# A change to a kernel

A Trainium2 kernel in raw Bass. Each change is traced through the code before it is run; then its result is given, and at the end why.

## The inputs

From the reference program:

~~~python
kernel_name = 'mk_sandwich_d1_jaxref_r4_3a0c24'
~~~

The reference program's inputs, by name, type and shape:

~~~text
L0_attn_x: float32 [16, 1024, 256]
L0_attn_Wq: float32 [256, 256]
L0_attn_Wk: float32 [256, 256]
L0_attn_Wv: float32 [256, 256]
L0_attn_Wo: float32 [256, 256]
L0_attn_lambda_q1: float32 [8]
L0_attn_lambda_k1: float32 [8]
L0_attn_lambda_q2: float32 [8]
L0_attn_lambda_k2: float32 [8]
L0_attn_subln_g: float32 [16]
L0_ffn_gate_w: float32 [32, 256]
L0_ffn_gate_b: float32 [32]
L0_ffn_w1: float32 [32, 257, 1024]
L0_ffn_w2: float32 [32, 1025, 256]
~~~

## The kernel

This version passes the check below. Parts that the changes do not touch are left out, as marked.

~~~python
import math
from contextlib import ExitStack
import numpy as np
import concourse.bass as bass
from concourse import mybir
F32 = mybir.dt.float32
BF16 = mybir.dt.bfloat16
ALU = mybir.AluOpType
ACT = mybir.ActivationFunctionType
AX = mybir.AxisListType
P = 128
S, D = 1024, 256
HEADS, HD = 16, 8
QKH = 2 * HEADS
VD = 2 * HD
EXPERTS, HIDDEN, TOPK = 32, 1024, 8
TILES = S // P
KC = D // P
HALF = S // 2
PARTS = 3
PAIR = 2
STACK_BUFS = 4
QUAD = 4
PRODUCTS = 6 * HD
SCORE_ROW, TRY_ROW = 0, 64
LAMBDA_INIT = 0.8 - 0.6 * math.exp(-0.3 * 12)
SCALE = HD ** -0.5
# ... lines 28 to 30 left out
def stack_loads(queue, q_scr, k_scr, first_head, q_stack, k_stack, loaded):
    heads_q = q_scr[bass.ds(first_head, QUAD)].rearrange("h r d s -> (r d) h s")
    heads_k = k_scr[bass.ds(first_head, QUAD)].rearrange("h r d s -> (r d) h s")
    for first_row in (SCORE_ROW, TRY_ROW):
        row = first_row
        for parts in (3, 2, 1):
            rows = parts * HD
            queue.dma_start(q_stack[row:row + rows].rearrange("r pair c s -> r (pair c) s"),
                            heads_q[0:rows]).then_inc(loaded, 16)
            row += rows
        row = first_row
        for part, copies in enumerate((3, 2, 1)):
            for _ in range(copies):
                queue.dma_start(k_stack[row:row + HD].rearrange("r pair c s -> r (pair c) s"),
# ... lines 45 to 50 stand in the diff
class Build:
    def __init__(self, nc, io, batches, ctx):
        self.nc, self.io, self.B = nc, io, batches
        def shared(name, shape):
            return ctx.enter_context(nc.sbuf_tensor(name, shape, F32))
        self.ident = shared("ident", [P, P])
        self.wo_in, self.gain = shared("wo_in", [P, KC, D]), shared("gain", [P, 1])
# ... lines 58 to 63 stand in the diff
        self.q_scr = scratch("q_parts", (b * QKH, PARTS, HD, S), BF16)
        self.k_scr = scratch("k_parts", (b * QKH, PARTS, HD, S), BF16)
        self.v_scr = scratch("v_tiles", (b * HEADS, P, VD * TILES), F32)
        self.max_scr = scratch("max_parts", (b * QKH // 2, PARTS, 2, S), BF16)
        self.attn_scr = scratch("attention", (b * D, S), F32)
        self.x1_scr = scratch("x1", (b * S, D), F32)
        self.pick_scr = scratch("picked", (b * EXPERTS, S), F32)
        self.o_scr = scratch("expert_out", (b * EXPERTS, D), F32)
    def project(self):
        nc, io, B = self.nc, self.io, self.B
        CHUNKS = 2 * KC
        RING = CHUNKS
        pairs = B // 2
        with ExitStack() as ctx:
            def sb(name, shape, dt=F32):
                return ctx.enter_context(nc.sbuf_tensor("pr_" + name, shape, dt))
            def sem(name):
                return ctx.enter_context(nc.semaphore("pr_" + name))
# ... lines 82 to 85 left out
            minus_half = sb("minus_half", [P, TILES])
# ... lines 87 to 89 left out
            neg_mean, bias = sb("neg_mean", [P, TILES]), sb("bias", [P, TILES])
            xn = sb("xn", [P, TILES, D])
# ... lines 92 to 96 left out
            ps_t = ctx.enter_context(nc.psum_tensor("pr_ps_t", [P, 2, HALF], F32))
            ps_q = ctx.enter_context(nc.psum_tensor("pr_ps_q", [P, 2, S], F32))
            ps_v = ctx.enter_context(nc.psum_tensor("pr_ps_v", [P, 2, 2 * D], F32))
            const_loaded, later_loaded, pool_set = sem("const_loaded"), sem("later_loaded"), sem("pool_set")
            ones_set, stacks_loaded = sem("ones_set"), sem("stacks_loaded")
            x_loaded = [sem("x_loaded0"), sem("x_loaded1")]
            var_done, rstd_done, xn_ready = sem("var_done"), sem("rstd_done"), sem("xn_ready")
            t_done, t_copied = sem("t_done"), sem("t_copied")
            q_done = sem("q_done")
            v_done, v_copied = sem("v_done"), sem("v_copied")
            products_done, add_done, rest_done = sem("products_done"), sem("add_done"), sem("rest_done")
# ... lines 108 to 113 stand in the diff
            block = ctx.enter_context(nc.Block())
            def batches(eng, slot, drain):
                def pair(i, first, last):
                    for u in range(2):
                        for ch in range(CHUNKS):
                            slot(2 * i + u, i, u, ch, lambda lag: not first or CHUNKS * u + ch >= lag, not last or u == 0,
                                 not last)
                pair(0, True, pairs == 1)
                if pairs > 2:
                    with hinted(nc, eng, 1, pairs - 1) as i:
                        pair(i, False, False)
                if pairs > 1:
                    pair(pairs - 1, False, True)
                drain()
            @block.sync
            def _(sp):
# ... lines 130 to 154 left out
                def batch(n, u, more):
                    if more:
                        load(n + 3, 1 - u)
                    for ch in range(CHUNKS):
                        scr = self.q_scr if ch < KC else self.k_scr
                        sp.wait_ge(part3_done, CHUNKS * n + ch + 1 + 2)
                        dst = scr[bass.ds(n * QKH, QKH)]
                        side = slice(ch % KC * HALF_HD, (ch % KC + 1) * HALF_HD)
                        for r in range(PARTS):
                            sp.dma_start(dst[:, r, side], parts[:, ch, r, :]).then_inc(parts_stored[ch], 16)
                        if ch == 1:
                            sp.wait_ge(v_copied, CHUNKS * (n + 1) + 2)
# ... lines 167 to 169 left out
                if pairs > 2:
                    with hinted(nc, sp, 0, pairs - 2) as i:
                        for u in range(2):
# ... lines 173 to 184 stand in the diff
                    sp.wait_ge(v_stored[u], 16 * (pairs + 1))
            @block.gpsimd
            def _(pool):
                nc.gpsimd.memset(minus_half[:], -0.5).then_inc(pool_set, 1)
                nc.gpsimd.memset(ones[:], 1.0).then_inc(ones_set, 1)
                pool.wait_ge(pool_set, 1)
                pool.wait_ge(ones_set, 1)
                pool.sem_inc(part3_done, 2)
                def scale(m):
                    pool.wait_ge(var_done, m + 1)
                    if not (isinstance(m, int) and m == 0):
                        pool.sem_inc(pool_passed, 1)
                        pool.wait_ge(xn_ready, 2 * m)
                    nc.gpsimd.tensor_tensor(rstd[:], var[:], minus_half[:], ALU.pow).then_inc(pool_step, 1)
                    pool.wait_ge(pool_step, m + 1)
                    nc.gpsimd.tensor_tensor(bias[:], neg_mean[:], rstd[:], ALU.mult).then_inc(rstd_done, 1)
# ... lines 201 to 209 left out
                def slot(n, i, u, ch, has, more, more2):
# ... lines 211 to 217 left out
                def drain():
                    c = CHUNKS * B
                    add(c - 1, (c - 1) % RING)
                    for c in range(CHUNKS * B - 3, CHUNKS * B):
                        third_part(c, c % RING)
# ... lines 223 to 272 left out
                def drain():
                    c = CHUNKS * B
                    first_part(c - 1, B - 1, (c - 1) % RING)
                    second_part(c - 2, (c - 2) % RING)
                    second_part(c - 1, (c - 1) % RING)
# ... lines 278 to 283 left out
            def _(dve):
# ... lines 285 to 287 left out
                def statistics(m, i, u):
# ... lines 289 to 291 left out
                    for t in range(TILES):
                        last = nc.vector.bn_stats(stats[:, t], x_in[:, u, t])
# ... lines 294 to 298 left out
                    for t in range(TILES):
                        last = nc.vector.bn_aggr(mean_var[:, t], stats[:, t])
# ... lines 301 to 309 left out
                def slot(n, i, u, ch, has, more, more2):
# ... lines 311 to 314 left out
                    first, second = (from_odd[:, 0], from_odd[:, 1]) if ch % 2 else (rotated[:, ch // 2, 0],
# ... lines 316 to 318 left out
                    nc.vector.tensor_tensor(first, ps_q[:, ch % 2], (sin if ch % 2 else cos)[:], ALU.mult)
                    if ch % 2 == 0 and has(4):
                        dve.wait_ge(rest_done, c - 2 + 2)
                    nc.vector.tensor_tensor(second, ps_q[:, ch % 2], (cos if ch % 2 else sin)[:], ALU.mult).then_inc(
                        products_done, 1)
                    if has(2):
# ... lines 325 to 334 stand in the diff
                batches(dve, slot, drain)
            @block.tensor
            def _(pe):
                pe.sem_inc(v_done, 8)
                pe.wait_ge(const_loaded, 16 * CONSTS)
                def transposes(m, banks):
                    for j in banks:
                        if j % KC == 0:
                            pe.wait_ge(xn_ready, 2 * m + j // KC + 1)
                        pe.wait_ge(t_copied, 4 * m + j - 1 + 2)
                        for t in range(4):
                            last = nc.tensor.transpose(ps_t[:, j % 2, t * P:(t + 1) * P],
                                                       xn[:, 4 * (j // KC) + t, (j % KC) * P:(j % KC + 1) * P], ident[:])
                        last.then_inc(t_done, 1)
                def slot(n, i, u, ch, has, more, more2):
                    c = CHUNKS * n + ch
                    if ch == 0:
                        pe.wait_ge(t_copied, 4 * (n + 1) + 2)
                    pe.wait_ge(products_done, c - 1 + 2)
                    cols = slice((ch % KC) * P, (ch % KC + 1) * P)
                    for half in range(2):
                        for k in range(KC):
                            last = nc.tensor.matmul(
                                ps_q[:, ch % 2, half * HALF:(half + 1) * HALF], w[:, k, ch // KC, cols],
                                xn_t[:, u, k, half * HALF:(half + 1) * HALF], start=(k == 0), stop=(k == KC - 1))
                    last.then_inc(q_done, 1)
# ... lines 361 to 363 left out
                    for j in range(2):
                        t = 2 * ch + j
                        for k in range(KC):
                            last = nc.tensor.matmul(
# ... lines 368 to 375 stand in the diff
        BUFS = STACK_BUFS
        AHEAD = 1
# ... lines 378 to 384 left out
        TRIES = QUAD * TILES
        SIDE = TRIES // 2
        BLK = 32
        BLOCKS = HALF // BLK
        loops = quads // BUFS - 1
        PE_HEAD, ACT_HEAD, DVE_HEAD = 200, 144, 192
        with ExitStack() as ctx:
            def sb(name, shape, dt=F32):
                return ctx.enter_context(nc.sbuf_tensor("at_" + name, shape, dt))
            def sem(name):
                return ctx.enter_context(nc.semaphore("at_" + name))
# ... lines 396 to 402 stand in the diff
            crossed, crossed_t = sb("crossed", [P, HALF + BLK]), sb("crossed_t", [P, HALF + BLK])
            second, both = sb("second", [P, BLOCKS, VD]), sb("both", [P, BLOCKS])
# ... lines 405 to 407 left out
            sixteen_eps, minus_half = sb("sixteen_eps", [P, BLOCKS]), sb("minus_half", [P, BLOCKS])
            out = sb("out", [P, 2, HALF // 2])
            lam_in, lam_prod = sb("lam_in", [P, 4, HD]), sb("lam_prod", [P, 2, HD])
            lam_dot, lam_exp, neg_lam = sb("lam_dot", [P, 2]), sb("lam_exp", [P, 2]), sb("neg_lam", [P, 1])
            ps_e = ctx.enter_context(nc.psum_tensor("at_ps_e", [P, SLOTS, HALF], F32))
# ... lines 413 to 419 stand in the diff
            scores_done, exp_done, sums_done, sums_read = (sem("scores_done"), sem("exp_done"), sem("sums_done"),
                                                           sem("sums_read"))
            tries_done, max_done, max_turned, split_done = (sem("tries_done"), sem("max_done"), sem("max_turned"),
                                                            sem("split_done"))
            max_stored, attn_done, out_done = sem("max_stored"), sem("attn_done"), sem("out_done")
            out_stored, pool_step = [sem("out_stored0"), sem("out_stored1")], sem("pool_step")
            ONES = 6
            SPLIT_STEPS, FINISH_STEPS = 4, 11
# ... lines 428 to 433 left out
            def bank(u, j):
                at = HALVES * u + j
                return {BUFS * HALVES - 2: 0, BUFS * HALVES - 1: 2}.get(at, at % SLOTS)
# ... lines 437 to 439 left out
            def _(sp):
                for j, name in enumerate(("lambda_q1", "lambda_k1", "lambda_q2", "lambda_k2")):
                    sp.dma_start(lam_in[:, j], io[name].unsqueeze(0).to_broadcast([P, HD])).then_inc(lam_loaded, 16)
                def load_stacks(n, u):
                    stack_loads(sp, self.q_scr, self.k_scr, QUAD * n, q_stack[:, u], k_stack[:, u], stacks_loaded[u])
                def load_rows(n, u, c):
                    sp.wait_ge(split_done, 2 * n + c + 1)
                    maxima = self.max_scr[bass.ds(2 * n + c, 1)]
# ... lines 448 to 464 left out
                def store(n, u):
                    sp.wait_ge(out_done, n + 1)
                    for g in range(QUAD):
                        rows = self.attn_scr[bass.ds(2 * VD * n + VD * (g // 2), VD)]
# ... lines 469 to 476 left out
                def second_half(n, u, more, load):
# ... lines 478 to 480 left out
                    if load:
                        sp.wait_ge(scores_done, HALVES * (n + 1))
                        load_stacks(n + BUFS, u)
                sp.wait_ge(ones_set, ONES)
                for u in range(AHEAD):
# ... lines 486 to 491 stand in the diff
                        n = BUFS * i + u
                        second_half(n, u, True, True)
# ... lines 494 to 501 left out
                for u in range(2):
                    sp.wait_ge(out_stored[u], 16 * QUAD * (1 + quads // 2))
            @block.gpsimd
            def _(pool):
                nc.gpsimd.memset(v[:, :, :, 0:VD * TILES], 1.0).then_inc(ones_set, 1)
# ... lines 507 to 570 left out
                start, steps = 2 * AHEAD * SPLIT_STEPS, 2 * SPLIT_STEPS + FINISH_STEPS
# ... lines 572 to 578 left out
            def _(act):
# ... lines 580 to 583 left out
                def exponentials(n, u, first, end):
                    for j in range(first, end):
# ... lines 586 to 588 left out
                        nc.scalar.activation(e[:, j % E_BUFS], ps_e[:, bank(u, j)], ACT.Exp,
                                             scale=SCALE).then_inc(exp_done, 1)
                def copy_sums(n, c):
                    act.wait_ge(sums_done, GROUPS * n + TILES * (c + 1) + E_GROUPS)
                    act.wait_ge(crossed_done, 2 * n + 2)
                    nc.scalar.copy(sums[:, c], ps_o[:]).then_inc(sums_read, 1)
                def turn(n, u, last):
# ... lines 596 to 598 left out
                    if not last:
# ... lines 600 to 602 left out
                with hinted(nc, act, 0, loops, slot=ACT_HEAD) as i:
                    for u in range(BUFS):
                        turn(BUFS * i + u, u, False)
                for u in range(BUFS):
# ... lines 607 to 615 stand in the diff
                    dve.wait_ge(tries_done, TRIES * m + j + 1)
                    nc.vector.reduce_max(largest[:, u % 2, j // SIDE, j % SIDE:j % SIDE + 1], ps_m[:, j % 2], AX.X).then_inc(max_done, 1)
                def turn_maxima(m, u, c):
                    dve.wait_ge(max_done, TRIES * m + SIDE * (c + 1) + 2)
                    if not (isinstance(m, int) and m == 0 and c == 0):
                        dve.wait_ge(split_done, 2 * m + c)
                    nc.vector.transpose(largest_t[:], largest[:, u % 2, c]).then_inc(max_turned, 1)
# ... lines 623 to 625 left out
                def turn_out(n, u):
                    dve.wait_ge(attn_done, n + 1)
                    dve.wait_ge(out_stored[u % 2], 16 * QUAD * ((n + 2 - u % 2) // 2))
                    nc.vector.transpose(out[:, u % 2], attn_t[:].rearrange("p b s v -> p (b s v)")).then_inc(out_done, 1)
                def period(n, u, g, tries, rows=True, last_quad=True, this_quad=True):
                    if tries:
                        maximum(n + AHEAD, u + AHEAD, 2 * g)
                    if g == 0 and rows:
                        turn_maxima(n, u, 1)
                    if g == TILES and tries:
                        turn_maxima(n + 1, u + 1, 0)
                    if g == TURN_SUMS and last_quad:
                        turn_sums(n - 1)
                    if g == TURN_OUT and last_quad:
# ... lines 640 to 649 stand in the diff
                last.then_inc(lam_step, 1)
                dve.wait_ge(lam_step, 1)
                nc.vector.reduce_sum(lam_dot[:], lam_prod[:], AX.X).then_inc(lam_dots, 1)
                dve.wait_ge(lam_exps, 1)
                nc.vector.tensor_scalar(neg_lam[:], lam_exp[:, 1:2], lam_exp[:, 0:1], -LAMBDA_INIT, ALU.subtract,
                                        ALU.add).then_inc(lam_done, 1)
                for g in range(DVE_HEAD_PERIODS):
                    period(0, 0, g, True, rows=False, last_quad=False)
                def turn(n, u, tries, next_tries, rows):
                    for g in range(DVE_HEAD_PERIODS, GROUPS):
                        period(n, u, g, tries, rows)
                    for g in range(DVE_HEAD_PERIODS):
                        period(n + 1, u + 1, g, next_tries, rows)
                with hinted(nc, dve, 0, loops, slot=DVE_HEAD) as i:
                    for u in range(BUFS):
                        turn(BUFS * i + u, u, True, True, True)
                for u in range(BUFS):
                    turn(BUFS * loops + u, u, u < BUFS - AHEAD, u + 1 < BUFS - AHEAD, u < BUFS - AHEAD)
# ... lines 668 to 674 stand in the diff
                    rows = slice(SCORE_ROW, SCORE_ROW + PRODUCTS + PARTS)
                    pe.wait_ge(exp_done, HALVES * n + j + 1 - scores_since(u, j) + SLOTS)
                    nc.tensor.matmul(ps_e[:, bank(u, j)],
                                     k_stack[rows, u, pair, c, kt * P:(kt + 1) * P],
                                     q_stack[rows, u, pair, c, half * HALF:(half + 1) * HALF],
                                     start=True, stop=True, tile_position=(SCORE_ROW, 0)).then_inc(scores_done, 1)
                def weighted_sums(i, u, g, columns):
# ... lines 682 to 687 left out
                    if columns.start == 0:
                        pe.wait_ge(exp_done, HALVES * n + QUAD * (g + 1) + SLOTS)
                    first = (0 if c else VD * TILES) + kt
                    for tile in range(QUAD):
                        last = nc.tensor.matmul(
# ... lines 693 to 698 left out
                def attempt(m, u, j, half):
                    c, pair, t = j // SIDE, j % SIDE // TILES, j % TILES
                    rows = slice(TRY_ROW, TRY_ROW + PRODUCTS)
                    if half == 0:
                        pe.wait_ge(max_done, TRIES * m + j + 1)
                    last = nc.tensor.matmul(ps_m[:, j % 2, half * HALF:(half + 1) * HALF],
# ... lines 705 to 709 left out
                def period(i, u, g, tries, last_quad=True, this_quad=True):
# ... lines 711 to 714 left out
                    if g == 0 and tries:
                        pe.wait_ge(stacks_loaded[u2], 16 * STACK_DMAS * (i2 + 1))
                    for x in range(QUAD):
# ... lines 718 to 725 left out
                        if this_quad:
                            score(n, u, QUAD * g + x)
                        if tries:
# ... lines 729 to 735 stand in the diff
                    period(0, 0, g, True, last_quad=False)
                def turn(i, u, tries, next_tries, next_quad):
                    for g in range(HEAD, GROUPS):
# ... lines 739 to 741 left out
                with hinted(nc, pe, 0, loops, slot=PE_HEAD) as i:
# ... lines 743 to 746 left out
    def route(self):
        nc, io, B = self.nc, self.io, self.B
        merged_t = self.merged_t
        TURN = 4
        ROWS = PAIR * EXPERTS
        turns = B // TURN
        BANKS = TILES // 2
        SIDE = TILES // 2
        TRANSPOSES, MERGES = 4, 3
        TURN_USES = TURN * TRANSPOSES + 2 * MERGES
        with ExitStack() as ctx:
            def sb(name, shape, dt=F32):
                return ctx.enter_context(nc.sbuf_tensor("ro_" + name, shape, dt))
            def sem(name):
                return ctx.enter_context(nc.semaphore("ro_" + name))
            ident, wo_in, gain, gate_w, gate_b = self.ident, self.wo_in, self.gain, self.gate_w, self.gate_b
            wo = sb("wo", [P, KC, D])
            eps, minus_half, zeros = sb("eps", [P, TILES]), sb("minus_half", [P, TILES]), sb("zeros", [P, TILES])
            attn = sb("attn", [P, 2, KC, S])
            x_in = sb("x_in", [P, 2, TILES, D])
            y_stats, y_mv = sb("y_stats", [P, TILES, 6]), sb("y_mv", [P, TILES, 2])
            y_var, y_rstd = sb("y_var", [P, TILES]), sb("y_rstd", [P, TILES])
# ... lines 769 to 774 stand in the diff
            logits, weights = sb("logits", [ROWS, S]), sb("weights", [ROWS, S])
            others, picked = sb("others", [ROWS, S]), sb("picked", [ROWS, 2, S])
            top, neg_max = sb("top", [ROWS, TOPK]), sb("neg_max", [ROWS, 1])
            total, inv_total = sb("total", [ROWS, 1]), sb("inv_total", [ROWS, 1])
            picked_t = sb("picked_t", [P, TILES, ROWS])
            merged = sb("merged", [ROWS, D])
            ps_y = ctx.enter_context(nc.psum_tensor("ro_ps_y", [P, TILES, D], F32))
            ps_t = ctx.enter_context(nc.psum_tensor("ro_ps_t", [P, 2, HALF], F32))
            ps_l = ctx.enter_context(nc.psum_tensor("ro_ps_l", [P, S], F32))
            pool_set, wo_done, first_loaded = sem("pool_set"), sem("wo_done"), sem("first_loaded")
            attn_loaded, x_loaded = [sem("attn_loaded0"), sem("attn_loaded1")], [sem("x_loaded0"), sem("x_loaded1")]
            y_done, y_var_done, y_rstd_done = sem("y_done"), sem("y_var_done"), sem("y_rstd_done")
            z_done, x1_done, x_var_done, x_rstd_done = sem("z_done"), sem("x1_done"), sem("x_var_done"), sem("x_rstd_done")
# ... lines 788 to 794 stand in the diff
            x = io["x"].rearrange("b (t p) d -> b p t d", p=P)
            block = ctx.enter_context(nc.Block())
            def rounds(eng, one):
                for u in range(TURN):
# ... lines 799 to 805 left out
            def uses_before(i, u):
                if isinstance(i, int) and i == 0:
                    return TRANSPOSES * max(0, u - 2)
                in_turn = TRANSPOSES * u + MERGES * (u // 2)
                if isinstance(i, int) and i == turns:
                    in_turn = (0, TRANSPOSES, 2 * TRANSPOSES + MERGES, 2 * TRANSPOSES + MERGES)[u]
                return TURN_USES * i - 2 * TRANSPOSES - 2 * MERGES + in_turn
            def bank(i, u, use):
# ... lines 814 to 820 stand in the diff
                for u in range(2):
                    sp.dma_start(attn[:, u], self.attn_scr[u * D:(u + 1) * D].rearrange("(k p) s -> p k s", p=P)).then_inc(
                        attn_loaded[u], 16)
                    sp.dma_start(x_in[:, u], x[u]).then_inc(x_loaded[u], 16)
                def one(i, u, y, norm, turn, gate, more=True):
                    n = TURN * i + u
# ... lines 827 to 830 left out
                    if gate and u % 2 == 1:
                        q = 2 * i - 2 + u // 2
                        sp.wait_ge(picked_done, q + 1)
# ... lines 834 to 860 left out
                for u in range(2):
                    sp.wait_ge(x1_stored[u], 16 * (B // 2) + 16)
                    sp.wait_ge(picked_stored[u], 16 * (B // PAIR // 2) + 16)
            @block.gpsimd
            def _(pool):
                nc.gpsimd.memset(eps[:], EPS).then_inc(pool_set, 1)
                nc.gpsimd.memset(minus_half[:], -0.5).then_inc(pool_set, 1)
                nc.gpsimd.memset(zeros[:], 0.0).then_inc(pool_set, 1)
                nc.gpsimd.memset(merged_t[:], 0.0).then_inc(pool_set, 1)
                pool.wait_ge(pool_set, 4)
                for u in range(2):
# ... lines 872 to 878 stand in the diff
                        nc.gpsimd.tensor_tensor(y_var[:, tiles], y_mv[:, tiles, 1], eps[:, tiles], ALU.add).then_inc(pool_step, 1)
                        pool.wait_ge(pool_step, links + 1)
                        nc.gpsimd.tensor_tensor(y_rstd[:, tiles], y_var[:, tiles], minus_half[:, tiles], ALU.pow).then_inc(
                            pool_step, 1)
                        pool.wait_ge(pool_step, links + 2)
                        nc.gpsimd.tensor_tensor(y_shift[:, tiles], y_mv[:, tiles, 0], y_rstd[:, tiles], ALU.mult).then_inc(
                            pool_step, 1)
                        pool.wait_ge(pool_step, links + 3)
                        nc.gpsimd.tensor_tensor(y_bias[:, tiles], zeros[:, tiles], y_shift[:, tiles], ALU.subtract).then_inc(
                            y_rstd_done, 1)
                    if y:
                        scale(0, steps)
                        steps = steps + 3
                    if norm:
# ... lines 893 to 900 stand in the diff
                        for side in range(2):
                            tiles = slice(side * SIDE, (side + 1) * SIDE)
                            pool.wait_ge(z_done, 2 * n + side + 1 + 2)
                            nc.gpsimd.tensor_tensor(x1[:, u % 2, tiles], x1[:, u % 2, tiles], x_in[:, u % 2, tiles],
# ... lines 905 to 907 left out
            def _(act):
                act.wait_ge(pool_set, 4)
                act.sem_inc(t_copied, 2)
                act.sem_inc(z_done, 2)
                def one(i, u, y, norm, turn, gate):
                    n, use = TURN * i + u, uses_before(i, u)
                    q = 2 * i - 2 + u // 2
                    merge = gate and u % 2 == 1
                    turned, picks, merging, merge_turned = places(turn, merge)
                    def norm_y(side):
                        act.wait_ge(y_rstd_done, 2 * n + side + 1)
                        for t in range(side * SIDE, (side + 1) * SIDE):
                            out = nc.scalar.activation(x1[:, u % 2, t], ps_y[:, t], ACT.Identity, bias=y_bias[:, t:t + 1],
                                                       scale=y_rstd[:, t:t + 1])
                        out.then_inc(z_done, 1)
                    def copy_transposed(js):
                        for j in js:
# ... lines 925 to 933 stand in the diff
                        copy_transposed((0, 1))
                    if y:
                        act.wait_ge(x1_stored[u % 2], 16 * (2 * i + u // 2) + 16)
                        norm_y(0)
                    if gate and u % 2 == 0:
                        act.wait_ge(max_done, q + 1)
# ... lines 940 to 945 stand in the diff
                        copy_transposed((2, 3))
                    if merge:
                        act.wait_ge(t_done, use + merge_turned + 1)
                        nc.scalar.copy(merged_t[:, :, :, bass.ds(PAIR * q, PAIR)],
                                       ps_t[:, bank(i, u, merge_turned), 0:KC * ROWS].rearrange(
# ... lines 951 to 956 stand in the diff
                nc.vector.tensor_scalar(wo[:].rearrange("p k n -> p (k n)"), wo_in[:].rearrange("p k n -> p (k n)"),
                                        gain[:], math.sqrt(VD) * (1.0 - LAMBDA_INIT), ALU.mult, ALU.mult).then_inc(wo_done, 1)
                for j in range(2):
                    dve.sem_inc(picked_stored[j], 16)
                def one(i, u, y, norm, turn, gate):
                    n = TURN * i + u
                    q = 2 * i - 2 + u // 2
                    b = (u - 1) % 2
                    def y_statistics(side):
                        for bank in range(side * BANKS // 2, (side + 1) * BANKS // 2):
                            dve.wait_ge(y_done, BANKS * n + bank + 1)
# ... lines 968 to 985 left out
                    if norm:
# ... lines 987 to 993 left out
                        for t in range(TILES):
                            out = nc.vector.bn_aggr(x_mv[:, t], x_stats[:, t])
                        out.then_inc(x_var_done, 1)
                    if y:
                        y_statistics(1)
                    if norm:
# ... lines 1000 to 1006 stand in the diff
                    if gate and u % 2 == 0:
                        nc.vector.match_replace(out=others[:], in_to_replace=top[:], in_values=logits[:],
# ... lines 1009 to 1015 left out
                        nc.vector.scalar_tensor_tensor(out=picked[:, u // 2], in0=others[:], scalar=inv_total[:],
                                                       in1=weights[:], op0=ALU.mult, op1=ALU.mult).then_inc(picked_done, 1)
                rounds(dve, one)
            @block.tensor
            def _(pe):
                pe.wait_ge(wo_done, 1)
                def one(i, u, y, norm, turn, gate):
                    n, use = TURN * i + u, uses_before(i, u)
                    q = 2 * i - 2 + u // 2
                    merge = gate and u % 2 == 1
                    turned, picks, merging, merge_turned = places(turn, merge)
                    ring = [ps_t[:, bank(i, u, k)] for k in range(TRANSPOSES + MERGES)]
                    def project(banks):
                        for bank in banks:
                            pe.wait_ge(z_done, 2 * n + bank // 2 + 1)
                            for t in (2 * bank, 2 * bank + 1):
                                for k in range(KC):
                                    out = nc.tensor.matmul(ps_y[:, t], attn[:, u % 2, k, t * P:(t + 1) * P], wo[:, k],
                                                           start=(k == 0), stop=(k == KC - 1))
                            out.then_inc(y_done, 1)
                    def transposes(js):
                        for j in js:
                            pe.wait_ge(t_copied, use + turned[j] + 1)
                            for t in range(SIDE):
                                out = nc.tensor.transpose(ring[turned[j]][:, t * P:(t + 1) * P],
                                                          xn[:, (u - 2) % TURN, SIDE * (j // KC) + t, (j % KC) * P:(j % KC + 1) * P],
                                                          ident[:])
                            out.then_inc(t_done, 1)
# ... lines 1044 to 1049 stand in the diff
                        pe.wait_ge(t_copied, use + picks + 1)
                        pe.sem_inc(pe_passed, 1)
                        for t in range(TILES):
# ... lines 1053 to 1063 stand in the diff
                        pe.wait_ge(t_copied, use + merging + 1)
                        for t in range(TILES):
                            for j in range(PAIR):
                                out = nc.tensor.matmul(ring[merging][j * EXPERTS:(j + 1) * EXPERTS, 0:D],
                                                       picked_t[:, t, j * EXPERTS:(j + 1) * EXPERTS],
                                                       xn[:, (u - 1 + j) % TURN, t], start=(t == 0), stop=(t == TILES - 1),
# ... lines 1070 to 1075 stand in the diff
                        pe.sem_inc(pe_passed, 1)
                        pe.wait_ge(t_copied, use + merge_turned + 1)
                        pe.sem_inc(pe_passed, 1)
# ... lines 1079 to 1082 left out
                        out.then_inc(t_done, 1)
                    if turn and u % 2 == 1:
                        pe.wait_ge(t_copied, use + turned[3] + 1 + 2)
# ... lines 1086 to 1088 left out
                        for half in range(2):
                            for k in range(KC):
                                for j in range(PAIR):
                                    out = nc.tensor.matmul(
                                        ps_l[j * EXPERTS:(j + 1) * EXPERTS, half * HALF:(half + 1) * HALF], gate_w[:, k],
                                        xn_t[:, j, k, half * HALF:(half + 1) * HALF], start=(k == 0), stop=(k == KC - 1),
                                        tile_position=(0, 32 * j))
                        out.then_inc(logits_done, 1)
                rounds(pe, one)
    def experts(self):
        nc, io, B = self.nc, self.io, self.B
        merged_t = self.merged_t
        quads = EXPERTS // 4
        JC = HIDDEN // P
        with ExitStack() as ctx:
            def sb(name, shape, dt=F32):
                return ctx.enter_context(nc.sbuf_tensor("ex_" + name, shape, dt))
            def sem(name):
                return ctx.enter_context(nc.semaphore("ex_" + name))
# ... lines 1108 to 1114 left out
            ps_t = ctx.enter_context(nc.psum_tensor("ex_ps_t", [P, JC, P], F32))
# ... lines 1116 to 1118 left out
            staged, h_done, gelu_done, t_done, t_copied = (sem("staged"), sem("h_done"), sem("gelu_done"), sem("t_done"),
                                                           sem("t_copied"))
# ... lines 1121 to 1240 left out
    def scatter(self):
        nc, io, B = self.nc, self.io, self.B
        BUFS = 4
        RING = 4
        SIDE = TILES // 2
        with ExitStack() as ctx:
            def sb(name, shape, dt=F32):
                return ctx.enter_context(nc.sbuf_tensor("sc_" + name, shape, dt))
            def sem(name):
                return ctx.enter_context(nc.semaphore("sc_" + name))
            minus_half, zeros = sb("minus_half", [P, SIDE]), sb("zeros", [P, 1])
# ... lines 1252 to 1256 left out
            ps = ctx.enter_context(nc.psum_tensor("sc_ps", [P, RING, SIDE, D], F32))
# ... lines 1258 to 1407 left out
        with (nc.sbuf_tensor("q_stack", [P, STACK_BUFS, 2, 2, S], BF16) as b.q_stack,
              nc.sbuf_tensor("k_stack", [P, STACK_BUFS, 2, 2, S], BF16) as b.k_stack):
# ... lines 1410 to 1433 left out
def kernel(**inputs):
# ... lines 1435 to 1443 left out
    io = {name: nc.dram_tensor(f"in_{name}", a.shape, mybir.dt.from_np(a.dtype), kind="ExternalInput").ap()
          for name, a in arrays.items()}
    batches = arrays["x"].shape[0]
    io["out"] = nc.dram_tensor("out", (batches, S, D), F32, kind="ExternalOutput").ap()
# ... lines 1448 to 1450 left out
~~~

## The check

Each version is built for the chip and then run in the instruction-level simulator with its race detector on. The run must end, and the outputs must be finite and agree with the reference within bounds. A version can fail by a data race, a semaphore race, a deadlock, NaN or inf, wrong values, a read of memory that it has not written, or a refusal by the build. The simulator fills memory that was never written with NaN and refuses most reads of bytes that still belong to an earlier tile.

## Change 1, to the kernel above

~~~diff
--- before.py
+++ after.py
@@ -45,6 +45,8 @@
                                 heads_k[part * HD:(part + 1) * HD]).then_inc(loaded, 16)
                 row += HD
 STACK_DMAS = 2 * (3 + 6)
+FIRST_STACKS = 2
+FIRST_TRIES = 2 * TILES
 def hinted(nc, eng, first, end, slot=None):
     head = {} if slot is None else {eng.engine: slot}
     return nc.Fori(first, end, engines=(eng.engine,), hint_back_edge=True, head_slot=head)
@@ -58,6 +60,7 @@
         self.gate_w, self.gate_b = shared("gate_w", [P, KC, EXPERTS]), shared("gate_b", [PAIR * EXPERTS, 1])
         self.one_hot = shared("one_hot", [EXPERTS, EXPERTS, 32])
         self.b1, self.b2 = shared("b1", [EXPERTS, HIDDEN]), shared("b2", [EXPERTS, D])
+        self.largest = shared("largest", [P, 2, 2, 32])
         def scratch(name, shape, dtype):
             return nc.dram_tensor(name, shape, dtype).ap()
         b = batches
@@ -108,6 +111,7 @@
             part1_done, part2_done, part3_done = sem("part1_done"), sem("part2_done"), sem("part3_done")
             parts_stored = [sem(f"parts_stored{j}") for j in range(RING)]
             v_stored = [sem("v_stored0"), sem("v_stored1")]
+            largest_set, tries_done, max_done = sem("largest_set"), sem("tries_done"), sem("max_done")
             dve_step, pool_step, passed, pool_passed = sem("dve_step"), sem("pool_step"), sem("passed"), sem("pool_passed")
             x = io["x"].rearrange("b (t p) d -> b p t d", p=P)
             CONSTS, LATER = 6, 6 + PAIR + P // VD
@@ -173,12 +177,13 @@
                             batch(2 * i + u, u, True)
                 for n in range(B - 4, B):
                     u = n - (B - 4)
-                    for ch in range(CHUNKS):
-                        sp.wait_ge(parts_stored[ch], 16 * PARTS * 2)
-                    stack_loads(sp, self.q_scr, self.k_scr, QUAD * u, self.q_stack[:, u], self.k_stack[:, u], stacks_loaded)
+                    if u < FIRST_STACKS:
+                        for ch in range(CHUNKS):
+                            sp.wait_ge(parts_stored[ch], 16 * PARTS * 2)
+                        stack_loads(sp, self.q_scr, self.k_scr, QUAD * u, self.q_stack[:, u], self.k_stack[:, u], stacks_loaded)
                     batch(n, n % 2, n + 3 < B)
                 sp.wait_ge(later_loaded, 16 * LATER)
-                sp.wait_ge(stacks_loaded, 16 * STACK_DMAS * STACK_BUFS)
+                sp.wait_ge(stacks_loaded, 16 * STACK_DMAS * FIRST_STACKS)
                 for j in range(RING):
                     sp.wait_ge(parts_stored[j], 16 * PARTS * (B + 1))
                 for u in range(2):
@@ -325,10 +330,19 @@
                         leave_out(c - 2, (ch - 2) % RING)
                     if ch == 1 and more2:
                         statistics(n + 2, i + 1, u)
+                def maxima(first, end):
+                    for j in range(first, end):
+                        dve.wait_ge(tries_done, j + 1)
+                        nc.vector.reduce_max(self.largest[:, 0, 0, j:j + 1], ps_q[:, j % 2], AX.X).then_inc(max_done, 1)
                 def drain():
                     c = CHUNKS * B
+                    maxima(0, 3)
                     leave_out(c - 2, (c - 2) % RING)
+                    maxima(3, 7)
                     leave_out(c - 1, (c - 1) % RING)
+                    maxima(7, FIRST_TRIES)
+                nc.vector.memset(self.largest[:], 0.0).then_inc(largest_set, 1)
+                dve.wait_ge(largest_set, 1)
                 statistics(0, 0, 0)
                 statistics(1, 0, 1)
                 dve.wait_ge(const_loaded, 16 * CONSTS)
@@ -368,8 +382,23 @@
                                 ps_v[:, ch % 2, j * D:(j + 1) * D], xn_t[:, u, k, t * P:(t + 1) * P], w[:, k, 2, :],
                                 start=(k == 0), stop=(k == KC - 1))
                     last.then_inc(v_done, 1)
+                def drain():
+                    rows = slice(TRY_ROW, TRY_ROW + PRODUCTS)
+                    pe.wait_ge(stacks_loaded, 16 * STACK_DMAS * FIRST_STACKS)
+                    for j in range(FIRST_TRIES):
+                        if j < 2:
+                            pe.wait_ge(products_done, CHUNKS * B - 1 + j + 2)
+                        else:
+                            pe.wait_ge(max_done, j - 1)
+                        pair, t = j // TILES, j % TILES
+                        for half in range(2):
+                            last = nc.tensor.matmul(ps_q[:, j % 2, half * HALF:(half + 1) * HALF],
+                                                    self.q_stack[rows, 0, pair, 0, t * P:(t + 1) * P],
+                                                    self.k_stack[rows, 0, pair, 0, half * HALF:(half + 1) * HALF],
+                                                    start=True, stop=True, tile_position=(TRY_ROW, 0))
+                        last.then_inc(tries_done, 1)
                 transposes(0, range(4))
-                batches(pe, slot, lambda: None)
+                batches(pe, slot, drain)
     def attend(self):
         nc, io, B = self.nc, self.io, self.B
         quads = B * QKH // QUAD
@@ -396,7 +425,7 @@
             q_stack, k_stack = self.q_stack, self.k_stack
             v = sb("v", [P, BUFS, 2, 3 * VD * TILES])
             e = sb("e", [P, E_BUFS, HALF])
-            largest, largest_t = sb("largest", [P, 2, 2, BLK]), sb("largest_t", [P, BLK])
+            largest, largest_t = self.largest, sb("largest_t", [P, BLK])
             zeros, negated, rest = sb("zeros", [P, BLK]), sb("negated", [P, BLK]), sb("rest", [P, BLK])
             parts = sb("parts", [P, PARTS, BLK], BF16)
             sums, totals = sb("sums", [P, 2, HALF]), sb("totals", [P, 2, BLK])
@@ -413,7 +442,7 @@
             ps_m = ctx.enter_context(nc.psum_tensor("at_ps_m", [P, 2, S], F32))
             ps_o = ctx.enter_context(nc.psum_tensor("at_ps_o", [P, HALF], F32))
             lam_loaded, lam_dots, lam_exps = sem("lam_loaded"), sem("lam_dots"), sem("lam_exps")
-            lam_done, lam_step, ones_set, largest_set = sem("lam_done"), sem("lam_step"), sem("ones_set"), sem("largest_set")
+            lam_done, lam_step, ones_set = sem("lam_done"), sem("lam_step"), sem("ones_set")
             stacks_loaded = [sem(f"stacks_loaded{u}") for u in range(BUFS)]
             rows_loaded = [[sem(f"rows_loaded{c}{u}") for u in range(BUFS)] for c in range(2)]
             v_loaded = [sem(f"v_loaded{u}") for u in range(BUFS)]
@@ -486,6 +515,8 @@
                     load_v(u, u)
                     for c in range(2):
                         load_rows(u, u, c)
+                for u in range(FIRST_STACKS, BUFS):
+                    load_stacks(u, u)
                 first_half(0, 0, True)
                 with hinted(nc, sp, 0, loops) as i:
                     for u in range(BUFS):
@@ -607,9 +638,7 @@
                     turn(BUFS * loops + u, u, u == BUFS - 1)
             @block.vector
             def _(dve):
-                nc.vector.memset(largest[:], 0.0).then_inc(largest_set, 1)
-                dve.wait_ge(largest_set, 1)
-                dve.sem_inc(max_done, 2)
+                dve.sem_inc(max_done, 2 + FIRST_TRIES)
                 for u in range(2):
                     dve.sem_inc(out_stored[u], 16 * QUAD)
                 def maximum(m, u, j):
@@ -640,10 +669,10 @@
                         turn_out(n - 1, u - 1)
                     if tries:
                         maximum(n + AHEAD, u + AHEAD, 2 * g + 1)
-                for j in range(TRIES):
+                turn_maxima(0, 0, 0)
+                for j in range(FIRST_TRIES, TRIES):
                     maximum(0, 0, j)
-                    if j % SIDE == SIDE - 1:
-                        turn_maxima(0, 0, j // SIDE)
+                turn_maxima(0, 0, 1)
                 dve.wait_ge(lam_loaded, 64)
                 for j in range(2):
                     last = nc.vector.tensor_tensor(lam_prod[:, j], lam_in[:, 2 * j], lam_in[:, 2 * j + 1], ALU.mult)
@@ -668,7 +697,8 @@
             @block.tensor
             def _(pe):
                 pe.sem_inc(sums_done, E_GROUPS)
-                for u in range(BUFS):
+                pe.sem_inc(tries_done, FIRST_TRIES)
+                for u in range(FIRST_STACKS):
                     pe.sem_inc(stacks_loaded[u], 16 * STACK_DMAS)
                 def score(n, u, j):
                     c, kt, pair, half = j // 32, j // QUAD % TILES, j // 2 % 2, j % 2
@@ -729,7 +759,7 @@
                             attempt(n + AHEAD, u2, 2 * g + x // 2, x % 2)
                 for u in range(AHEAD):
                     pe.wait_ge(stacks_loaded[u], 16 * STACK_DMAS)
-                    for j in range(TRIES):
+                    for j in range(FIRST_TRIES, TRIES):
                         for half in range(2):
                             attempt(u, u, j, half)
                 for g in range(HEAD):
@@ -769,6 +799,7 @@
             y_shift, y_bias = sb("y_shift", [P, TILES]), sb("y_bias", [P, TILES])
             x_stats, x_mv = sb("x_stats", [P, TILES, 6]), sb("x_mv", [P, TILES, 2])
             x_var, x_rstd = sb("x_var", [P, TILES]), sb("x_rstd", [P, TILES])
+            x_shift, x_bias = sb("x_shift", [P, TILES]), sb("x_bias", [P, TILES])
             x1 = sb("x1", [P, 2, TILES, D])
             xn = sb("xn", [P, TURN, TILES, D])
             xn_t = sb("xn_t", [P, PAIR, KC, S])
@@ -788,7 +819,7 @@
             xn_done, t_done, t_copied = sem("xn_done"), sem("t_done"), sem("t_copied")
             logits_done, logits_read, max_done, weights_done = (sem("logits_done"), sem("logits_read"), sem("max_done"),
                                                                 sem("weights_done"))
-            picked_done = sem("picked_done")
+            picked_done, xn2_done = sem("picked_done"), sem("xn2_done")
             x1_stored, picked_stored = [sem("x1_stored0"), sem("x1_stored1")], [sem("picked_stored0"), sem("picked_stored1")]
             y_step, x_step, gate_step, pool_step = sem("y_step"), sem("x_step"), sem("gate_step"), sem("pool_step")
             passed, pe_passed = sem("passed"), sem("pe_passed")
@@ -814,7 +845,7 @@
                 return (use + (0 if isinstance(i, int) and i == 0 else u // 2 * MERGES)) % 2
             def places(turn, merge):
                 if turn and merge:
-                    return (1, 2, 4, 5), 0, 3, 6
+                    return (0, 1, 4, 5), 2, 3, 6
                 return (0, 1, 2, 3), 0, 1, 2
             @block.sync
             def _(sp):
@@ -872,7 +903,7 @@
                     pool.sem_inc(x1_stored[u], 16)
                 def one(i, u, y, norm, turn, gate):
                     n = TURN * i + u
-                    steps = 7 * n - 1 if norm else 0
+                    steps = 9 * n - 3 if norm else 0
                     def scale(side, links):
                         tiles = slice(side * SIDE, (side + 1) * SIDE)
                         pool.wait_ge(y_var_done, 2 * n + side + 1)
@@ -893,8 +924,12 @@
                         pool.wait_ge(x_var_done, n)
                         nc.gpsimd.tensor_tensor(x_var[:], x_mv[:, :, 1], eps[:], ALU.add).then_inc(pool_step, 1)
                         pool.wait_ge(pool_step, steps + 1)
-                        nc.gpsimd.tensor_tensor(x_rstd[:], x_var[:], minus_half[:], ALU.pow).then_inc(x_rstd_done, 1)
-                        steps = steps + 1
+                        nc.gpsimd.tensor_tensor(x_rstd[:], x_var[:], minus_half[:], ALU.pow).then_inc(pool_step, 1)
+                        pool.wait_ge(pool_step, steps + 2)
+                        nc.gpsimd.tensor_tensor(x_shift[:], x_mv[:, :, 0], x_rstd[:], ALU.mult).then_inc(pool_step, 1)
+                        pool.wait_ge(pool_step, steps + 3)
+                        nc.gpsimd.tensor_tensor(x_bias[:], zeros[:], x_shift[:], ALU.subtract).then_inc(x_rstd_done, 1)
+                        steps = steps + 3
                     if y:
                         scale(1, steps)
                         pool.wait_ge(x_loaded[u % 2], 16 * (2 * i + u // 2 + 1))
@@ -925,9 +960,6 @@
                             act.wait_ge(t_done, use + turned[j] + 1)
                             nc.scalar.copy(xn_t[:, u % 2, j % KC, (j // KC) * HALF:(j // KC + 1) * HALF],
                                            ps_t[:, bank(i, u, turned[j])]).then_inc(t_copied, 1)
-                    if merge:
-                        act.wait_ge(t_done, use + picks + 1)
-                        nc.scalar.copy(picked_t[:].rearrange("p t e -> p (t e)"), ps_t[:, bank(i, u, picks)]).then_inc(t_copied, 1)
                     if turn:
                         if not (isinstance(i, int) and i == 0):
                             act.wait_ge(logits_done, 2 * i - 1 + u // 2)
@@ -940,6 +972,9 @@
                         nc.scalar.activation(weights[:], logits[:], ACT.Exp, bias=neg_max[:], accum_out=total[:]).then_inc(
                             weights_done, 1)
                     if merge:
+                        act.wait_ge(t_done, use + picks + 1)
+                        nc.scalar.copy(picked_t[:].rearrange("p t e -> p (t e)"), ps_t[:, bank(i, u, picks)]).then_inc(t_copied, 1)
+                    if merge:
                         act.wait_ge(t_done, use + merging + 1)
                         nc.scalar.copy(merged[:], ps_t[0:ROWS, bank(i, u, merging), 0:D]).then_inc(t_copied, 1)
                     if turn:
@@ -951,6 +986,12 @@
                                            "p (k b e) -> p k e b", k=KC, b=PAIR)).then_inc(t_copied, 1)
                     if y:
                         norm_y(1)
+                    if norm:
+                        act.wait_ge(x_rstd_done, n)
+                        for t in range(SIDE, TILES):
+                            out = nc.scalar.activation(xn[:, (u - 1) % TURN, t], x1[:, (u - 1) % 2, t], ACT.Identity,
+                                                       bias=x_bias[:, t:t + 1], scale=x_rstd[:, t:t + 1])
+                        out.then_inc(xn2_done, 1)
                 rounds(act, one)
             @block.vector
             def _(dve):
@@ -1000,7 +1041,7 @@
                         dve.wait_ge(x_rstd_done, n)
                         if gate and u % 2 == 1:
                             dve.wait_ge(t_done, uses_before(i, u) + places(turn, True)[2] + 1)
-                        for t in range(TILES):
+                        for t in range(SIDE):
                             out = nc.vector.tensor_scalar(xn[:, (u - 1) % TURN, t], x1[:, b, t], x_mv[:, t, 0:1],
                                                           x_rstd[:, t:t + 1], ALU.subtract, ALU.mult)
                         out.then_inc(xn_done, 1)
@@ -1044,6 +1085,11 @@
                     if y:
                         pe.wait_ge(attn_loaded[u % 2], 16 * (2 * i + u // 2 + 1))
                         project((0, 1))
+                    if turn:
+                        pe.wait_ge(xn_done, n - 1)
+                        transposes((0, 1))
+                    if y:
+                        project((2, 3))
                     if merge:
                         pe.wait_ge(picked_done, q + 1)
                         pe.sem_inc(pe_passed, 1)
@@ -1053,11 +1099,6 @@
                             out = nc.tensor.transpose(ring[picks][:, t * ROWS:(t + 1) * ROWS],
                                                       picked[:, (u - 1) // 2, t * P:(t + 1) * P], ident[0:ROWS, 0:ROWS])
                         out.then_inc(t_done, 1)
-                    if turn:
-                        pe.wait_ge(xn_done, n - 1)
-                        transposes((0, 1))
-                    if y:
-                        project((2, 3))
                     if merge:
                         pe.wait_ge(t_copied, use + picks + 1 + 2)
                         pe.sem_inc(pe_passed, 1)
@@ -1070,6 +1111,7 @@
                                                        tile_position=(0, 32 * j))
                         out.then_inc(t_done, 1)
                     if turn:
+                        pe.wait_ge(xn2_done, n - 1)
                         transposes((2, 3))
                     if merge:
                         pe.wait_ge(t_copied, use + merging + 1 + 2)
~~~

### Trace

1. Hunks in order.
 - Constants `FIRST_STACKS = 2` and `FIRST_TRIES = 16`.
 - Shared `self.largest` [P,2,2,32].
 - Project semaphores `largest_set`, `tries_done`, `max_done`.
 - SP in project loads stacks 0 and 1 only, and the `stacks_loaded` total changes.
 - DVE gains `maxima` in the drain, plus a memset.
 - PE gains a drain of tries into `ps_q`.
 - Attend: `largest` aliased, `largest_set` dropped, SP loads stacks 2 and 3, seeds for `max_done`, `tries_done` and `stacks_loaded`, tries start at 16.
 - Route: new `x_shift`, `x_bias`, `xn2_done`; `places` reordered; Pool step counts; Pool computes a bias; ACT copies reordered; ACT normalises tiles 4..7 of `xn`, DVE tiles 0..3; PE order changed.

2. Project, PE drain. Slot c waits `products_done` at c-1+2, so the seed is 2 and it needs c-1 products. Try 0 overwrites `ps_q[:, 0]`, last read by chunk 4B-2. It waits 4B-1+2, which is 4B-1 products. Try 1 waits 4B+2, all products. Try 2 waits `max_done` 1 and try 15 waits 14, each meaning the max of j-2. One bank per half, K = 48 rows from partition 64, bf16 operands. Bank reuse closes.

3. Does the drain read loaded stacks? PE waits `stacks_loaded` at 16*18*2 = 576, the full total of both loads, so no partial DMA can satisfy it. Both loads are issued before `batch(B-3)`, and their `parts_stored` waits of 96 mean seed 48 plus batch 0. Quads 0 and 1 lie in batch 0's 32 heads. Ordered.

4. Can the DVE drain hang? DVE waits `tries_done` 1, 2, 3 before `leave_out(4B-2)`. PE needs the stacks, the products, and then `max_done` from those same maxima. SP's loads depend only on earlier batches. Nothing printed that PE needs comes from the delayed `leave_out` calls. No cycle is visible.

5. `largest` contents: memset to 0 and `largest_set` waited for, then columns 0..15 of [0,0] get tries 0..15, which in attend are c = 0 (SIDE = 16). Attend reads this after the project block ends, as it already does with `q_stack`. Columns 16..31 stay zero.

6. Attend counts. `max_done` starts at 18. `turn_maxima(0,0,0)` waits 0+16+2 = 18, met. PE try 16 waits 17 and try 17 waits 18, both met on fresh banks; try 18 waits 19, after `maximum` 16. `tries_done` starts at 16 and `maximum` 16 waits 17. `turn_maxima(0,0,1)` waits 34 = 18+16. These agree.

7. Stacks 2 and 3 are loaded by SP after `load_rows(0,0,1)`, which waits `split_done` 2. That needs only quad 0's tries, on stack 0. PE seeds `stacks_loaded[0]` and `[1]`; the others receive 288 by DMA, and waits of 288*(i2+1) still match. No deadlock.

8. Route ring order. With turn and merge, PE issues uses 0,1 (transposes), 2 (picks), 3 (merging), 4,5, then 6. ACT copies 0,1, then 2, 3, 4,5, 6. PE waits `use + k + 1` with seed 2, so use k follows copy k-2. Both orders agree.

9. Pool steps: round 0 gives 6 increments, a full round now 6+3 = 9. Round n starts at 6+9(n-1) = 9n-3, as written. Within norm the waits are steps+1, +2, +3. Correct.

10. `xn` ownership. ACT writes tiles 4..7 of slot (u-1)%4. Merging at u = 1 reads slots 0 and 1, and ACT has waited `use + merging + 1` earlier in that round, so that WAR closes. PE transposes (0,1) read tiles 0..3 under `xn_done` n-1, and (2,3) read tiles 4..7 under `xn2_done` n-1. RAW closes. `x1` is complete, because `x_rstd_done` n follows `x_var_done`, taken from statistics of `x1`.

11. Next: who holds Pool back from overwriting `x_rstd` and `x_bias` while ACT reads them? Both are single-buffered. In round n ACT runs `norm_y(1)`, whose last activation raises `z_done`, and only after it the four activations reading `x_bias[:, t:t + 1]` and `x_rstd[:, t:t + 1]`, ending in `xn2_done`. In round n+1 Pool writes `x_rstd` and then `x_bias` after `pool.wait_ge(x_var_done, n)` at its new n. Before this change the big reader of `x_rstd` was DVE, which itself raises the next `x_var_done`.

12. Trace n = 1, then n = 2. ACT round 1: `norm_y(1)` brings `z_done` to 2+4 = 6, then the reads of `x_bias`. Pool round 1 waits `z_done` 2+1+1+2 = 6 at side 1, adds `x_in`, and supplies batch 1's `x1`. DVE round 2 takes statistics of it and raises `x_var_done` to 2. Pool round 2 proceeds to write `x_rstd` and `x_bias`. Every link from ACT starts at `norm_y(1)`, before the reads.

13. Could another path close it? Pool's `scale(0)` in round 2 waits `y_var_done` 5, from DVE, from `y_done`, from PE `project((0, 1))`. That waits `z_done` 2*2+0+1 = 5, ACT's `norm_y(0)` of round 1, again before the reads. PE awaits `xn2_done` only in `transposes((2, 3))`, with n-1 = 1 in round 2, after the project calls; that result feeds ACT. `xn2_done` has no other wait. ACT's later increments, `t_copied` and `z_done` of round 2, are not awaited by Pool before its norm writes.

14. DVE lines 968 to 985 and 987 to 993 are left out. They are unchanged, so they cannot name `xn2_done`. In gated even rounds they might wait on a later ACT copy of logits; rounds 1 and 2 are expected to have no gate yet, so such a wait would not cover them. No printed line orders the pair.

15. Is it only nominal? Four activations of 256 elements take about 2 us by the Trainium skill's ScalarE timing, while Pool's add and DVE's statistics take longer, so values probably survive. The Trainium skill's overview page says engines are independent and ordered only through semaphores. FIFO order inside ACT orders neither Pool nor its writes.

16. Forecast. Project and attend changes close by count, as do the ring order and `xn` reuse. The fault is the unordered pair ACT read against Pool write on `x_bias` and `x_rstd` across adjacent rounds, present on every schedule as a missing edge. Wrong values and a hang are not expected. A data race is the forecast, with some doubt from the omitted DVE lines.

Verdict before the run: it fails with a data race (chance of passing: 17 in 100).

### Result

The version failed with a data race.

~~~text
RaceCondition: Single-core race (core 0)
WRITE(ro_x_rstd) without proper synchronization with prior op READ(ro_x_rstd) which is Activation instruction #8850, but this WRITE is only synchronized with Activation instructions through #8849.
Prior Instruction I-10428 : ACT Activation wait:S[ro_x_rstd_done]>=1 out=[dt.float32@ro_xn_set+1024:[[8192, 128], [1, 256]]] in=[dt.float32@ro_x1_set+1024:[[4096, 128], [1, 256]], dt.float32@ro_x_bias_set+4:[[8, 128], [1, 1]], dt.float32@ro_x_rstd_set+4:[[8, 128], [1, 1]], 0] func=ActivationFunctionType.Identity 
Current Instruction I-10091 :  PL TensorTensor wait:S[ro_pool_step]>=19 out=[dt.float32@ro_x_rstd_set:[[8, 128], [1, 8]]] in=[dt.float32@ro_x_var_set:[[8, 128], [1, 8]], dt.float32@ro_minus_half_set:[[8, 128], [1, 8]]] op=AluOpType.pow  update:S[ro_pool_step]++1
~~~

## Trying a fix

Steps 11 to 13 found this fault: the Pool `pow` I-10091 rewrites `ro_x_rstd` while synchronised with Activation only through #8849, and its reader I-10428 is #8850. Pool must wait for `xn2_done` n-1; placed before `x_rstd`, that wait also covers `x_bias`.

~~~diff
--- before.py
+++ after.py
@@ -923,4 +923,6 @@
                     if norm:
                         pool.wait_ge(x_var_done, n)
+                        if not (isinstance(n, int) and n == 1):
+                            pool.wait_ge(xn2_done, n - 1)
                         nc.gpsimd.tensor_tensor(x_var[:], x_mv[:, :, 1], eps[:], ALU.add).then_inc(pool_step, 1)
                         pool.wait_ge(pool_step, steps + 1)
~~~

ACT raises `xn2_done` once per norm round, so n-1 covers its reads of round n-1 before Pool writes `x_rstd` or `x_bias` in round n. No `pool_step` count moves. ACT's round n-1 needs nothing from Pool's norm of round n, so no cycle is visible. The remaining risk is a second race hidden behind this one, likely only in the reordered ACT and PE work or in left-out lines. Chance of passing: 86 in 100.

The patched version passed the check.

The pass confirms that the new edge removes the race and that the check finds no second fault behind it; the patched version was not run on a chip. It cures the fault. Pool's `x_var` add, which shares nothing with ACT, now waits too; the wait could stand before the `ALU.pow`. "Pool must wait" is too strong: putting ACT's new loop before `norm_y(1)` would order the pair through `z_done`.

## Why change 1 failed

The rule is the race check's, and the Trainium skill's overview agrees: engines are ordered only through semaphores, and unsynced access to the same memory is a real hazard. In the passing kernel only DVE used `x_rstd` for all tiles, and did so before raising the next `x_var_done`, which Pool awaits. A chip is exposed too, since nothing there orders the pair either, but the version was not run on one.

The trace in hindsight. The forecast was right. Steps 11 to 13 decided it and hold. Step 14 rested on left-out DVE lines and on an expectation about gating; the result settles that nothing there orders the pair. Step 15's statement that values "probably survive" is a timing estimate and was not run. The patched version's pass agrees with the counts closed in steps 2 to 10, in the simulator only. The `x_bias` half of the finding is not named by the message; it has the same missing edge, and the repair's wait precedes that write as well.

To carry over. When part of a loop moves to another engine, follow each operand it reads to the next writer of the same bytes. If that writer is on another engine, check that its waits reach, directly or through other engines, an increment raised by the last moved read or by a compute instruction or drain after it on that engine, not one raised just before the reads.
